# A change to a kernel

A Trainium2 kernel in Tile for eight cores. Each change is traced through the code before it is run; then its result is given, and at the end why.

## The inputs

From the reference program:

~~~python
kernel_name = 'mk_seq_preln_d1_jaxref_r8_f2b9a6'
_drawn_inputs = setup_float32
def setup_float32(seed: int=0):
    np.random.seed(seed)
    _w = jnp.asarray
    def _L0_attn_setup():
        import jax, jax.numpy as jnp
        import numpy as np
        D_MODEL = 256
        N_HEADS = 16
        N_KV = 4
        GROUP = N_HEADS // N_KV
        D_K = D_MODEL // N_HEADS
        D_V = D_MODEL // N_KV
        THETA = 10000.0
        Q_DIM = N_HEADS * D_K
        K_DIM = N_KV * D_K
        V_DIM = N_KV * D_V
        def _apply_rope(t, sin, cos):
            half = t.shape[-1] // 2
            x1, x2 = (t[..., :half], t[..., half:])
            rot = jnp.concatenate([-x2, x1], axis=-1)
            return t * cos + rot * sin
        key = jax.random.key(0)
        k1, k2, k3 = jax.random.split(key, 3)
        x = jax.random.normal(k1, (2, 256, D_MODEL), dtype=jnp.float32)
        W_attn = jax.random.normal(k2, (D_MODEL, Q_DIM + K_DIM + V_DIM), dtype=jnp.float32) * 0.02
        W_out = jax.random.normal(k3, (N_HEADS * D_V, D_MODEL), dtype=jnp.float32) * 0.02
        b_out = jnp.zeros((D_MODEL,), dtype=jnp.float32)
        return {'x': x, 'W_attn': W_attn, 'W_out': W_out, 'b_out': b_out}
    _L0_attn_in = _L0_attn_setup()
    def _L0_ffn_setup():
        import jax, jax.numpy as jnp
        import numpy as np
        EPS = 1e-08
        def _quantize(w):
            gamma = jnp.mean(jnp.abs(w))
            return jnp.clip(jnp.round(w / (gamma + EPS)), -1.0, 1.0)
        def _bitlinear(x, w):
            return jnp.matmul(x, _quantize(w).T)
        key = jax.random.key(0)
        k1, k2, k3, k4 = jax.random.split(key, 4)
        d, h = (256, 704)
        x = jax.random.normal(k1, (4, 256, d), dtype=jnp.float32)
        w1 = jax.random.normal(k2, (h, d), dtype=jnp.float32)
        w2 = jax.random.normal(k3, (h, d), dtype=jnp.float32)
        w3 = jax.random.normal(k4, (d, h), dtype=jnp.float32)
        return {'x': x, 'w1': w1, 'w2': w2, 'w3': w3}
    _L0_ffn_in = _L0_ffn_setup()
    _d = {'L0_attn_x': _L0_attn_in['x'], 'L0_attn_W_attn': _L0_attn_in['W_attn'], 'L0_attn_W_out': _L0_attn_in['W_out'], 'L0_attn_b_out': _L0_attn_in['b_out'], 'L0_ffn_w1': _L0_ffn_in['w1'], 'L0_ffn_w2': _L0_ffn_in['w2'], 'L0_ffn_w3': _L0_ffn_in['w3']}
    _x0 = _d['L0_attn_x']
    _d['L0_attn_x'] = jax.random.normal(jax.random.fold_in(jax.random.key(0), 1), (1, 2048, 256), dtype=_x0.dtype)
    del _x0
    return _d
def setup_float32(seed=0):
    import zlib
    import numpy as np
    out = dict(_drawn_inputs(seed))
    spreads = {'L0_attn_b_out': (0.0, 0.304)}
    factors = {'L0_attn_W_attn': 6.77, 'L0_attn_W_out': 7.555}
    for name, (base, spread) in spreads.items():
        noise = np.random.default_rng([zlib.crc32(name.encode()), seed]).standard_normal(out[name].shape)
        drawn = base * np.exp(spread * noise) if base else spread * noise
        out[name] = jnp.asarray(drawn.astype(out[name].dtype))
    for name, factor in factors.items():
        out[name] = (out[name] * factor).astype(out[name].dtype)
    return out
def setup_inputs():
    return {k: jnp.asarray(v).astype(jnp.bfloat16) for k, v in setup_float32(0).items()}
~~~

## The kernel

This version passes the check below.

~~~python
from collections import deque
import numpy as np
import concourse.bass as bass
from concourse import mybir
F32 = mybir.dt.float32
BF16 = mybir.dt.bfloat16
F16 = mybir.dt.float16
ALU = mybir.AluOpType
ACTF = mybir.ActivationFunctionType
ENG = mybir.EngineType
D = 256
NH = 16
NG = 4
L = 2048
HID = 704
NCORE = 8
CORES = ("core_a", "core_b", "hbm")
HB = 6
GROUPS = [(ph, g) for ph in range(2) for g in (0, 2, 1, 3)]
LEAD = 8
SHIFTED = (4, 5, 6, 7)
FLAG_OK = 34.0 * 128 * NCORE
def input_shard_spec():
    return {
        "L0_attn_x": (None, CORES, None),
        "L0_ffn_w1": (CORES, None),
        "L0_ffn_w2": (CORES, None),
        "L0_ffn_w3": (CORES, None),
    }
def _rope_table():
    inv = 1.0 / 10000.0 ** (np.arange(0, 16, 2, dtype=np.float32) / np.float32(16))
    fr = np.arange(L, dtype=np.float32)[:, None] * inv[None, :].astype(np.float32)
    s, c = np.sin(fr), np.cos(fr)
    return np.concatenate([c, c, -s, s], axis=1).astype(np.float32)
def _ap(view, offset, dims):
    return bass.AP(view.tensor, view.offset + offset, [list(view.ap[0])] + [list(d) for d in dims])
def _exact_path(
    tc, cp, ex, psS, psA, xall, wa, wo, bo, rope_d, ident, identh, nhalf, w1q, w2q, w3q, out
):
    nc = tc.nc
    kT = cp.tile([128, L], F32, name="e_kT")
    vf = cp.tile([128, 16, 4, 65], BF16, name="e_vf")
    identf = cp.tile([128, 128], F32, name="e_identf")
    xv = xall[:].rearrange("p r (t d) -> p (r t) d", t=2)
    rope_n = rope_d[:, :].rearrange("(n p) c -> p n c", p=128)
    out_n = out[0].rearrange("(n p) d -> p n d", p=128)
    nc.vector.tensor_copy(out=identf[:], in_=identh[:])
    nc.vector.memset(vf[:, :, :, 64:65], 1.0)
    def norm(src, name):
        st = ex.tile([128, 6], F32, name="e_st")
        mv = ex.tile([128, 2], F32, name="e_mv")
        ve = ex.tile([128, 1], F32, name="e_ve")
        rs = ex.tile([128, 1], F32, name="e_rs")
        xn = ex.tile([128, D], F16, name="e_xn")
        nc.vector.bn_stats(out=st[:], in_=src)
        nc.vector.bn_aggr(out=mv[:], in_=st[:])
        nc.vector.tensor_scalar(out=ve[:], in0=mv[:, 1:2], scalar1=1e-5, scalar2=None, op0=ALU.add)
        nc.gpsimd.tensor_tensor(out=rs[:], in0=ve[:], in1=nhalf[:], op=ALU.pow)
        nc.vector.tensor_scalar(
            out=xn[:], in0=src, scalar1=mv[:, 0:1], scalar2=rs[:], op0=ALU.subtract, op1=ALU.mult
        )
        p = psA.tile([128, 2, 128], F16, name="e_xT", tag="m")
        for k in range(2):
            nc.tensor.transpose(p[:, k], xn[:, k * 128 : (k + 1) * 128], identh[:])
        xT = ex.tile([128, 2, 128], F16, name="e_xTs")
        nc.vector.tensor_copy(out=xT[:], in_=p[:])
        return xT
    def load(n):
        x = ex.tile([128, D], BF16, name="e_x")
        nc.vector.tensor_copy(out=x[:], in_=xv[:, bass.ds(n, 1)].rearrange("p n d -> p (n d)"))
        rope = ex.tile([128, 32], F32, name="e_rope")
        nc.sync.dma_start(out=rope[:], in_=rope_n[:, bass.ds(n, 1)].rearrange("p n c -> p (n c)"))
        return x, rope
    def rotate(dst, src, rope):
        tmp = ex.tile([128, 4, 16], F32, name="e_tmp")
        cosb = rope[:, 0:16].unsqueeze(1).to_broadcast([128, 4, 16])
        s0 = rope[:, 16:24].unsqueeze(1).to_broadcast([128, 4, 8])
        s1 = rope[:, 24:32].unsqueeze(1).to_broadcast([128, 4, 8])
        nc.vector.memset(dst[:], 0.0)
        nc.vector.tensor_tensor(out=dst[:, :, 0:16], in0=src, in1=cosb, op=ALU.mult)
        nc.vector.tensor_tensor(out=tmp[:, :, 0:8], in0=src[:, :, 8:16], in1=s0, op=ALU.mult)
        nc.vector.tensor_tensor(out=tmp[:, :, 8:16], in0=src[:, :, 0:8], in1=s1, op=ALU.mult)
        nc.vector.tensor_tensor(out=dst[:, :, 0:16], in0=dst[:, :, 0:16], in1=tmp[:], op=ALU.add)
    with tc.For_i(0, 16, 1) as n:
        x, rope = load(n)
        xT = norm(x[:], "k")
        pk = psA.tile([128, 512], F32, name="e_pk", tag="acc0")
        for k in range(2):
            nc.tensor.matmul(pk[:, 0:320], xT[:, k], wa[:, k, 256:576], start=k == 0, stop=k == 1)
        kr = ex.tile([128, 4, 32], F32, name="e_kr")
        rotate(kr, pk[:, 0:64].rearrange("p (g d) -> p g d", d=16), rope)
        pt = psA.tile([128, 128], F32, name="e_kTp", tag="acc1")
        nc.tensor.transpose(pt[:], kr[:].rearrange("p g c -> p (g c)"), identf[:])
        nc.vector.tensor_copy(out=kT[:, bass.ds(n * 128, 128)], in_=pt[:])
        nc.vector.tensor_copy(
            out=vf[:, bass.ds(n, 1), :, 0:64].rearrange("p n g e -> p (n g) e"),
            in_=pk[:, 64:320].rearrange("p (g e) -> p g e", e=64),
        )
    with tc.For_i(0, 16, 1) as n:
        x, rope = load(n)
        xT = norm(x[:], "q")
        pq = psA.tile([128, 512], F32, name="e_pq", tag="acc0")
        for k in range(2):
            nc.tensor.matmul(pq[:, 0:256], xT[:, k], wa[:, k, 0:256], start=k == 0, stop=k == 1)
        qh = pq[:, 0:256].rearrange("p (g j d) -> p j g d", g=4, j=4)
        qT = ex.tile([128, 4, 128], F32, name="e_qT")
        for j in range(4):
            qr = ex.tile([128, 4, 32], F32, name="e_qr")
            rotate(qr, qh[:, j], rope)
            pt = psA.tile([128, 128], F32, name="e_qTp", tag="acc1")
            nc.tensor.transpose(pt[:], qr[:].rearrange("p g c -> p (g c)"), identf[:])
            nc.vector.tensor_copy(out=qT[:, j], in_=pt[:])
        ctx = ex.tile([128, NH, 64], BF16, name="e_ctx")
        for h in range(NH):
            g, j = h // 4, h % 4
            pr = slice(32 * g, 32 * g + 16)
            mx = ex.tile([128, 2], F32, name="e_mx")
            ss = [psS.tile([128, 2, 512], F32, name="S") for _ in range(2)]
            for b in range(4):
                nc.tensor.matmul(
                    ss[b // 2][:, b % 2], qT[pr, j], kT[pr, b * 512 : (b + 1) * 512], start=True, stop=True
                )
            for b in range(2):
                nc.vector.tensor_reduce(
                    out=mx[:, b : b + 1], in_=ss[b][:].rearrange("p a c -> p (a c)"), axis=mybir.AxisListType.X, op=ALU.max
                )
            nm = ex.tile([128, 1], F32, name="e_nm")
            nc.vector.tensor_tensor(out=nm[:], in0=mx[:, 0:1], in1=mx[:, 1:2], op=ALU.max)
            nc.vector.tensor_scalar(out=nm[:], in0=nm[:], scalar1=-0.25, scalar2=None, op0=ALU.mult)
            p = ex.tile([128, L], BF16, name="e_p")
            for b in range(2):
                nc.scalar.activation(
                    out=p[:, b * 1024 : (b + 1) * 1024],
                    in_=ss[b][:].rearrange("p a c -> p (a c)"),
                    func=ACTF.Exp,
                    scale=0.25,
                    bias=nm[:],
                )
            pT = ex.tile([128, 16, 128], BF16, name="e_pT")
            for b in range(2):
                pp = psA.tile([128, 8, 128], BF16, name="e_pTp", tag=f"acc{b}")
                for u in range(8):
                    nc.tensor.transpose(pp[:, u], p[:, (8 * b + u) * 128 : (8 * b + u + 1) * 128], ident[:])
                nc.vector.tensor_copy(out=pT[:, 8 * b : 8 * b + 8], in_=pp[:])
            acc = psA.tile([128, 512], F32, name="e_acc", tag="acc2")
            for u in range(16):
                nc.tensor.matmul(acc[:, 0:65], pT[:, u], vf[:, u, g, :], start=u == 0, stop=u == 15)
            rl = ex.tile([128, 1], F32, name="e_rl")
            nc.vector.reciprocal(out=rl[:], in_=acc[:, 64:65])
            nc.vector.tensor_scalar(out=ctx[:, h], in0=acc[:, 0:64], scalar1=rl[:], scalar2=None, op0=ALU.mult)
        cp_ = psA.tile([128, 8, 128], BF16, name="e_cT", tag="m")
        for b in range(8):
            nc.tensor.transpose(cp_[:, b], ctx[:, 2 * b : 2 * b + 2].rearrange("p h e -> p (h e)"), ident[:])
        cT = ex.tile([128, 8, 128], BF16, name="e_cTs")
        nc.vector.tensor_copy(out=cT[:], in_=cp_[:])
        po = psA.tile([128, 512], F32, name="e_po", tag="acc2")
        for b in range(8):
            nc.tensor.matmul(po[:, 0:256], cT[:, b], wo[:, b], start=b == 0, stop=b == 7)
        y = ex.tile([128, D], F32, name="e_y")
        nc.vector.tensor_tensor(out=y[:], in0=po[:, 0:256], in1=x[:], op=ALU.add)
        nc.vector.tensor_tensor(out=y[:], in0=y[:], in1=bo[:], op=ALU.add)
        yT = norm(y[:], "y")
        hid = ex.tile([128, HB, 128], F16, name="e_hid")
        for b in range(HB):
            pf = psA.tile([128, 2, 128], F32, name="e_pf", tag="acc0")
            for u, wq in enumerate((w1q, w2q)):
                for k in range(2):
                    nc.tensor.matmul(
                        pf[:, u], wq[:, k, b * 128 : b * 128 + 128], yT[:, k], start=k == 0, stop=k == 1
                    )
            th = ex.tile([128, 128], F32, name="e_th")
            nc.scalar.activation(out=th[:], in_=pf[:, 0], func=ACTF.Tanh, scale=0.5)
            nc.vector.scalar_tensor_tensor(
                out=hid[:, b], in0=th[:], scalar=1.0, in1=pf[:, 1], op0=ALU.add, op1=ALU.mult
            )
        p3 = psA.tile([128, 512], F32, name="e_p3", tag="acc1")
        for b in range(HB):
            nc.tensor.matmul(p3[:, 0:256], hid[:, b], w3q[:, b], start=b == 0, stop=b == HB - 1)
        o = ex.tile([128, D], BF16, name="e_o")
        nc.vector.tensor_tensor(out=o[:], in0=p3[:, 0:256], in1=y[:], op=ALU.add)
        nc.sync.dma_start(out=out_n[:, bass.ds(n, 1)].rearrange("p n d -> p (n d)"), in_=o[:])
def kernel(tc, ins, outs):
    nc = tc.nc
    out = outs[0]
    x_d = ins["L0_attn_x"][0]
    wa_d, wo_d, bo_d = ins["L0_attn_W_attn"], ins["L0_attn_W_out"], ins["L0_attn_b_out"]
    w1_d, w2_d, w3_d = ins["L0_ffn_w1"], ins["L0_ffn_w2"], ins["L0_ffn_w3"]
    rope_d = nc.inline_tensor(_rope_table(), name="rope_tab")
    pid_s = nc.sync.partition_id()
    pid_v = nc.vector.partition_id()
    slots = [None] + [nc.vector.snap((pid_v + i) % 8) for i in range(1, 8)]
    with (
        tc.sbuf_pool(name="const", bufs=1) as cp,
        tc.sbuf_pool(name="pt", bufs=4) as ptp,
        tc.sbuf_pool(name="wk", bufs=2) as wk,
        tc.sbuf_pool(name="ex", bufs=1) as ex,
        tc.psum_pool(name="psS", bufs=2) as psS,
        tc.psum_pool(name="psA", bufs=1) as psA,
    ):
        x_sb = [cp.tile([128, D], BF16, name=f"x_sb{t}") for t in range(2)]
        wa = cp.tile([128, 2, 576], BF16, name="wa")
        rope = cp.tile([128, 2, 32], F32, name="rope")
        ropes = [cp.tile([128, 32], F32, name=f"ropes{t}") for t in range(2)]
        ident = cp.tile([128, 128], BF16, name="ident")
        identh = cp.tile([128, 128], F16, name="identh")
        zero = cp.tile([128, 512], BF16, name="zero")
        wo = cp.tile([128, 8, D], BF16, name="wo")
        bo = cp.tile([128, D], BF16, name="bo")
        w1s = cp.tile([88, D], BF16, name="w1s")
        w2s = cp.tile([88, D], BF16, name="w2s")
        w3s = cp.tile([32, HID], BF16, name="w3s")
        xb = cp.tile([128, 2, D], F32, name="xb")
        nhalf = cp.tile([128, 1], F32, name="nhalf")
        onesf = cp.tile([128, 128], F32, name="onesf")
        send = [cp.tile([128, 384], BF16, name=f"send{t}") for t in range(2)]
        recv = [cp.tile([128, 8, 384], BF16, name=f"recv{t}") for t in range(2)]
        kc = [cp.tile([128, 8, 128], F16, name=f"kc{t}") for t in range(2)]
        vc = [cp.tile([128, 8, 4, 65], BF16, name=f"vc{t}") for t in range(2)]
        qzt = [cp.tile([128, 4, 512], F16, name=f"qz{t}") for t in range(2)]
        qz = [[qzt[t][:, g] for g in range(4)] for t in range(2)]
        qT = [cp.tile([128, 512], F16, name=f"qT{t}") for t in range(2)]
        kzt = cp.tile([128, 2, 4, 128], F16, name="kz")
        kz = [[kzt[:, t, g] for g in range(4)] for t in range(2)]
        kcs = cp.tile([64, 8, 2, 128], F16, name="kcs")
        qzs = cp.tile([64, 512], F16, name="qzs")
        xs = cp.tile([128, 2, D], BF16, name="xs")
        xall = cp.tile([128, 8, 2 * D], BF16, name="xall")
        rlall = cp.tile([128, 32], F32, name="rlall")
        okx = cp.tile([128, 2], F32, name="okx")
        fsend = cp.tile([128, 2], F32, name="fsend")
        frecv = cp.tile([128, 8, 2], F32, name="frecv")
        flag = cp.tile([128, 1], mybir.dt.int32, name="flag")
        own_p = {}
        wsend = cp.tile([128, 552], BF16, name="wsend")
        wrecv = cp.tile([128, 8, 552], BF16, name="wrecv")
        w1q = cp.tile([128, 2, HB * 128], BF16, name="w1q")
        w2q = cp.tile([128, 2, HB * 128], BF16, name="w2q")
        w3q = cp.tile([128, HB, D], BF16, name="w3q")
        cT = [cp.tile([128, 8, 128], BF16, name=f"cT{t}") for t in range(2)]
        res = [cp.tile([128, D], BF16, name=f"res{t}") for t in range(2)]
        resr = [cp.tile([128, 8, D], BF16, name=f"resr{t}") for t in range(2)]
        nc.sync.dma_start(out=x_sb[0][:], in_=x_d[0:128, :])
        nc.scalar.dma_start(out=wa[:], in_=wa_d[:, :].rearrange("(k p) n -> p k n", p=128))
        nc.scalar.dma_start(out=x_sb[1][:], in_=x_d[128:256, :])
        nc.sync.dma_start(
            out=rope[:],
            in_=rope_d[:, :].rearrange("(r t p) c -> p r t c", p=128, t=2)[:, bass.ds(pid_s, 1)].rearrange("p r t c -> p (r t) c"),
        )
        nc.sync.dma_start(out=w1s[:], in_=w1_d[:, :])
        nc.sync.dma_start(out=w2s[:], in_=w2_d[:, :])
        nc.sync.dma_start(out=w3s[:], in_=w3_d[:, :])
        nc.sync.dma_start(out=bo[:], in_=bo_d[:].unsqueeze(0).to_broadcast([128, D]))
        nc.sync.dma_start(out=wo[:], in_=wo_d[:, :].rearrange("(b p) n -> p b n", p=128))
        rot = [[cp.tile([128, 640], F16, name=f"rot{t}{n}") for n in range(2)] for t in range(2)]
        cc_ctx = tc.collective(
            replica_groups=[list(range(8))],
            shared_outs=[recv[0][:], recv[1][:], wrecv[:], resr[0][:], resr[1][:], xall[:], frecv[:]],
            sems=11,
        )
        with cc_ctx as cc, tc.manual_schedule(engines={ENG.PE, ENG.Activation, ENG.DVE, ENG.Pool}):
            nc.gpsimd.memset(identh[:], 0.0)
            nc.gpsimd.affine_select(
                out=identh[:], in_=identh[:], compare_op=ALU.not_equal, fill=1.0, base=0, pattern=[[-1, 128]], channel_multiplier=1
            )
            for n in range(2):
                nc.gpsimd.memset(rot[0][n][:].bitcast(F32), 0.0)
            nc.gpsimd.memset(kzt[:].rearrange("p t g c -> p (t g c)").bitcast(F32), 0.0)
            nc.vector.memset(zero[:], 0.0)
            nc.vector.memset(nhalf[:], -0.5)
            nc.scalar.activation(out=wk.tile([128, 1], F32, name="warm")[:], in_=nhalf[:], func=ACTF.Exp)
            nc.vector.memset(onesf[:], 1.0)
            for t in range(2):
                nc.vector.memset(vc[t][:, :, :, 64:65], 1.0)
            def bcast(dst, src, k):
                inc = cc.remote_dma_broadcast_einops(
                    dst.bitcast(mybir.dt.uint16), src.bitcast(mybir.dt.uint16), remote_sem=cc.sems[k], repeat="R p f -> S p R f"
                )
                cc.wait_inc(cc.sems[k], inc, acquire=[dst])
            def warm_pe(n, cols=512):
                w = psS.tile([128, 2, 512], F32, name="S")
                for _ in range(n):
                    nc.tensor.matmul(w[:, 0, 0:cols], zero[:, 0:128], zero[:, 0:cols], start=True, stop=True, skip_group_check=True)
            def rstd(dst, mv):
                ve = wk.tile([128, 1], F32, name="ve")
                nc.vector.tensor_scalar(out=ve[:], in0=mv[:, 1:2], scalar1=1e-5, scalar2=None, op0=ALU.add)
                nc.gpsimd.tensor_tensor(out=dst[:], in0=ve[:], in1=nhalf[:], op=ALU.pow)
            def layernorm_stats(src):
                st = wk.tile([128, 6], F32, name="st")
                mv = wk.tile([128, 2], F32, name="mv")
                rs = wk.tile([128, 1], F32, name="rs")
                nc.vector.bn_stats(out=st[:], in_=src)
                nc.vector.bn_aggr(out=mv[:], in_=st[:])
                rstd(rs, mv)
                return mv, rs
            def front_T(t, xc):
                if t == 0:
                    ps = [psA.tile([128, 128], F16, name="xT", tag=tag)[:] for tag in ("m", "acc2")]
                else:
                    p = psA.tile([128, 2, 128], F16, name="xT", tag="acc2")
                    ps = [p[:, k] for k in range(2)]
                for k in range(2):
                    nc.tensor.transpose(ps[k], xc[:, k * 128 : (k + 1) * 128], identh[:])
                xT = wk.tile([128, 2, 128], F16, name="xTs")
                if t == 0:
                    nc.vector.tensor_copy(out=xT[:, 0], in_=ps[0])
                    nc.scalar.copy(out=xT[:, 1], in_=ps[1])
                else:
                    nc.scalar.copy(out=xT[:], in_=p[:])
                return xT
            def front_q(t, xT):
                pq = psA.tile([128, 512], F32, name="pq", tag=("acc0", "acc2")[t])[:]
                for k in range(2):
                    wq = wa[:, k, 0:256].rearrange("p (g j d) -> p j g d", g=4, j=4)
                    pqq = pq[:, 0:256].rearrange("p (j g d) -> p j g d", g=4, j=4)
                    nc.tensor.matmul(pqq, xT[:, k], wq, start=k == 0, stop=False, skip_group_check=True)
                    nc.tensor.matmul(
                        pq[:, 256:320], xT[:, k], wa[:, k, 256:320], start=False, stop=k == 1, skip_group_check=True
                    )
                return pq
            def front_v(t, xT):
                pv = psA.tile([128, 512], F32, name="pv", tag="acc1")[:]
                for k in range(2):
                    nc.tensor.matmul(pv[:, 0:256], xT[:, k], wa[:, k, 320:576], start=k == 0, stop=k == 1)
                return pv
            def rope_part(t, pq, lo, hi, ops=(0, 1)):
                n = hi - lo
                tab = ropes[t]
                qv = pq[:, 16 * lo : 16 * hi]
                if 0 in ops:
                    nc.vector.tensor_tensor(
                        out=rot[t][0][:, 32 * lo : 32 * hi].rearrange("p (h c) -> p h c", c=32)[:, :, 0:16],
                        in0=qv.rearrange("p (h c) -> p h c", c=16),
                        in1=tab[:, 0:16].unsqueeze(1).to_broadcast([128, n, 16]),
                        op=ALU.mult,
                    )
                if 1 in ops:
                    nc.vector.tensor_tensor(
                        out=_ap(rot[t][1][:, 32 * lo : 32 * hi], 0, [[32, n], [8, 2], [1, 8]]),
                        in0=_ap(qv, 8, [[16, n], [-8, 2], [1, 8]]),
                        in1=_ap(tab[:, 16:32], 0, [[0, n], [8, 2], [1, 8]]),
                        op=ALU.mult,
                    )
            def rot_k(t):
                pk = psA.tile([128, 128], F32, name="pk", tag=("m", "acc0")[t])
                for n in range(2):
                    nc.tensor.matmul(pk[:], rot[t][n][:, 512:640], identh[:], start=n == 0, stop=n == 1)
                    if t == 0 and n == 0:
                        yield
                if t == 0:
                    for g in (0, 2):
                        pr = slice(32 * g, 32 * g + 32)
                        nc.vector.tensor_copy(out=kz[t][g][pr, :], in_=pk[pr, :])
                nc.vector.tensor_copy(out=send[t][:, 0:128].bitcast(F16), in_=pk[:])
                for g in ((1, 3) if t == 0 else (0, 2, 1, 3)):
                    pr = slice(32 * g, 32 * g + 32)
                    eng = nc.gpsimd if t == 1 and g % 2 else nc.vector
                    eng.tensor_copy(out=kz[t][g][pr, :], in_=send[t][pr, 0:128].bitcast(F16))
            def rot_q(t):
                if t == 0:
                    banks = [psS.tile([128, 2, 512], F32, name="S")[:, 0, 0:256] for _ in range(2)]
                else:
                    one = psA.tile([128, 512], F32, name="pqt", tag="m")
                    banks = [one[:, 0:256], one[:, 256:512]]
                for n in range(2):
                    for j in range(4):
                        nc.tensor.matmul(
                            banks[j // 2][:, 128 * (j % 2) : 128 * (j % 2) + 128],
                            rot[t][n][:, 128 * j : 128 * j + 128],
                            identh[:],
                            start=n == 0 and j in ((0, 2) if t == 0 else (0,)),
                            stop=n == 1,
                            skip_group_check=True,
                        )
                    if n == 0:
                        yield
                if t == 0:
                    for u in range(2):
                        nc.scalar.copy(out=qT[0][:, 256 * u : 256 * u + 256], in_=banks[u])
                else:
                    nc.vector.tensor_copy(out=qT[1][:], in_=one[:])
            def fill_qz(t):
                for g in range(4):
                    pr = slice(32 * g, 32 * g + 32)
                    nc.gpsimd.tensor_copy(out=qz[t][g][pr, :], in_=qT[t][pr, :])
            def own_v(t):
                nc.vector.tensor_copy(
                    out=vc[t][:, 0, :, 0:64], in_=send[t][:, 128:384].rearrange("p (g e) -> p g e", e=64)
                )
            def compact():
                for i in range(1, 8):
                    for t in range(2):
                        src = recv[t][:, bass.ds(slots[i], 1)].rearrange("p r f -> p (r f)")
                        nc.vector.tensor_copy(out=kc[t][:, i], in_=src[:, 0:128].bitcast(F16))
                        nc.vector.tensor_copy(
                            out=vc[t][:, i, :, 0:64], in_=src[:, 128:384].rearrange("p (g e) -> p g e", e=64)
                        )
            def shift_side():
                nc.gpsimd.tensor_copy(out=qzs[:], in_=qz[1][3][64:128, :])
                for t in range(2):
                    nc.gpsimd.tensor_copy(out=kcs[:, 4:8, t], in_=kc[t][64:128, 4:8])
            def weights_sums(sel):
                sums = wsend[:, 544:550].bitcast(F32)
                for n, (w, np_) in enumerate(((w1s, 88), (w2s, 88), (w3s, 32))):
                    if n not in sel:
                        continue
                    nc.vector.tensor_reduce(
                        out=sums[0:np_, n : n + 1], in_=w[:], axis=mybir.AxisListType.X, op=ALU.add, apply_absolute_value=True
                    )
            def weights_send():
                p = psA.tile([128, 544], BF16, name="wT", tag="acc2")
                for n, w in enumerate((w1s, w2s)):
                    for k in range(2):
                        o = n * 176 + k * 88
                        nc.tensor.transpose(p[:, o : o + 88], w[:, k * 128 : (k + 1) * 128], ident[0:88, 0:88])
                yield
                for b in range(HB):
                    m = min(128, HID - b * 128)
                    o = 352 + b * 32
                    nc.tensor.transpose(p[0:m, o : o + 32], w3s[:, b * 128 : b * 128 + m], ident[0:32, 0:32])
                nc.vector.tensor_copy(out=wsend[:, 0:512], in_=p[:, 0:512])
                nc.vector.tensor_copy(out=wsend[0:64, 512:544], in_=p[0:64, 512:544])
                bcast(wrecv[:], wsend[:], 2)
            def weights_quant():
                tot = wk.tile([128, 3], F32, name="tot")
                nc.vector.tensor_reduce(
                    out=tot[:],
                    in_=wrecv[:, :, 544:550].bitcast(F32).rearrange("p r c -> p c r"),
                    axis=mybir.AxisListType.X,
                    op=ALU.add,
                )
                yield
                pg = psA.tile([128, 512], F32, name="pg", tag="m")
                nc.tensor.matmul(pg[:, 0:3], onesf[:], tot[:], start=True, stop=True)
                yield
                th = wk.tile([128, 3], F32, name="th")
                nth = wk.tile([128, 3], F32, name="nth")
                inv = 1.0 / float(HID * D)
                nc.vector.tensor_scalar(out=th[:], in0=pg[:, 0:3], scalar1=0.5 * inv, scalar2=0.5e-8, op0=ALU.mult, op1=ALU.add)
                nc.vector.tensor_scalar(out=nth[:], in0=th[:], scalar1=-1.0, scalar2=None, op0=ALU.mult)
                nq = [0]
                def quant(dst, src, n):
                    shape = [128] + list(src.shape[1:])
                    sz = int(np.prod(shape[1:]))
                    parts = []
                    nq[0] += 1
                    for nm, sc, op in (("pos", th, ALU.is_gt), ("neg", nth, ALU.is_lt)):
                        buf = cp.tile([128, 8, 88], BF16, name=f"{nm}{nq[0]}")
                        v = buf[:].rearrange("p a b -> p (a b)")[:, 0:sz].rearrange("p (a b) -> p a b", b=shape[2])
                        if n == 2:
                            nc.vector.tensor_scalar(
                                out=v, in0=src, scalar1=sc[:, n : n + 1], scalar2=0.5, op0=op, op1=ALU.mult
                            )
                        else:
                            nc.vector.tensor_scalar(out=v, in0=src, scalar1=sc[:, n : n + 1], scalar2=None, op0=op)
                        parts.append(v)
                    nc.gpsimd.tensor_tensor(out=dst, in0=parts[0], in1=parts[1], op=ALU.subtract)
                for n, dst in enumerate((w1q, w2q)):
                    for k in range(2):
                        o = n * 176 + k * 88
                        quant(dst[:, k, 0:HID].rearrange("p (r i) -> p r i", i=88), wrecv[:, :, o : o + 88], n)
                        yield
                for b in range(HB):
                    o = 352 + b * 32
                    quant(w3q[:, b].rearrange("p (r i) -> p r i", i=32), wrecv[:, :, o : o + 32], 2)
                    if b % 2:
                        yield
            def emit_S(item, split=False):
                s = psS.tile([128, 2, 512], F32, name="S")
                if item[0] == "own":
                    _, ph, t, half = item
                    w = 256 if split else 512
                    for o in range(0, 512, w):
                        for gg in range(2):
                            nc.tensor.matmul(
                                s[:, gg, o : o + w], kz[t][half + 2 * gg][:], qT[ph][:, o : o + w], start=True, stop=True
                            )
                else:
                    sides = [h[1] // 2 for h in item[1]]
                    if sides == [1, 1] and item[1][1][:2] == (1, 3) and item[1][1][3] in SHIFTED:
                        for u, (ph, g, t, i) in enumerate(item[1]):
                            if u == 0:
                                nc.tensor.matmul(s[:, u], kc[t][64:128, i], qz[ph][g][64:128, :], start=True, stop=True)
                            else:
                                nc.tensor.matmul(s[:, u], kcs[:, i, t], qzs[:], start=True, stop=True)
                        return s
                    for u, (ph, g, t, i) in enumerate(item[1]):
                        pr = slice(64 * sides[u], 64 * sides[u] + 64) if sides[0] != sides[1] else slice(0, 128)
                        nc.tensor.matmul(s[:, u], kc[t][pr, i], qz[ph][g][pr, :], start=True, stop=True)
                return s
            def emit_exp(item, s):
                if item[0] == "own":
                    p = cp.tile([128, 1024], BF16, name="own_p%d%d%d" % item[1:])
                    own_p[item[1:]] = p
                else:
                    p = ptp.tile([128, 1024], BF16, name="P")
                for w in [slice(0, 1024)] if item is not items[-1] else [slice(0, 512), slice(512, 1024)]:
                    nc.scalar.activation(
                        out=p[:, w], in_=s[:].rearrange("p a b -> p (a b)")[:, w], func=ACTF.Exp, scale=0.25
                    )
                return p
            accs, own_done = {}, set()
            def pv4(ph, g, p, off, t, i, last=False):
                first = (ph, g) not in accs
                if first:
                    accs[ph, g] = psA.tile([128, 512], F32, name="acc", tag=f"acc{GROUPS.index((ph, g)) % 3}")
                for j in range(4):
                    nc.tensor.matmul(
                        accs[ph, g][:, j * 65 : j * 65 + 65],
                        p[:, off + j * 128 : off + (j + 1) * 128],
                        vc[t][:, i, g, :],
                        start=first and j == 0,
                        stop=last,
                        skip_group_check=True,
                    )
            def pv_own(ph, g):
                for t in range(2):
                    pv4(ph, g, own_p[ph, t, g % 2], (g // 2) * 512, t, 0)
                    yield 132
                own_done.add((ph, g))
            po_t, held, flag_sender = {}, {}, []
            def send_x():
                for t in range(2):
                    nc.gpsimd.tensor_copy(out=xs[:, t], in_=x_sb[t][:])
                    lo = wk.tile([128, 1], F32, name="oklo")
                    hi = wk.tile([128, 1], F32, name="okhi")
                    nc.gpsimd.tensor_scalar(out=lo[:], in0=rs_x[t][:], scalar1=1e-3, scalar2=None, op0=ALU.is_ge)
                    nc.gpsimd.tensor_scalar(out=hi[:], in0=rs_x[t][:], scalar1=315.9, scalar2=None, op0=ALU.is_le)
                    nc.gpsimd.tensor_tensor(out=okx[:, t : t + 1], in0=lo[:], in1=hi[:], op=ALU.mult)
                bcast(xall[:], xs[:].rearrange("p t d -> p (t d)"), 5)
            def send_flag():
                lo = wk.tile([128, 32], F32, name="rllo")
                hi = wk.tile([128, 32], F32, name="rlhi")
                nc.gpsimd.tensor_scalar(out=lo[:], in0=rlall[:], scalar1=1e-30, scalar2=None, op0=ALU.is_ge)
                nc.gpsimd.tensor_scalar(out=hi[:], in0=rlall[:], scalar1=1e20, scalar2=None, op0=ALU.is_le)
                nc.gpsimd.tensor_tensor(out=lo[:], in0=lo[:], in1=hi[:], op=ALU.mult)
                for w in (16, 8, 4, 2):
                    nc.gpsimd.tensor_tensor(out=lo[:, 0:w], in0=lo[:, 0:w], in1=lo[:, w : 2 * w], op=ALU.add)
                nc.gpsimd.tensor_tensor(out=fsend[:], in0=lo[:, 0:2], in1=okx[:], op=ALU.add)
                yield
                bcast(frecv[:], fsend[:], 6)
            def recv_flag():
                tot = wk.tile([128, 1], F32, name="ftot")
                nc.vector.tensor_reduce(
                    out=tot[:], in_=frecv[:].rearrange("p r c -> p (r c)"), axis=mybir.AxisListType.X, op=ALU.add
                )
                yield
                pf = psA.tile([128, 512], F32, name="pflag", tag="acc1")
                nc.tensor.matmul(pf[:, 0:1], onesf[:], tot[:], start=True, stop=True)
                yield
                nc.vector.tensor_scalar(
                    out=flag[:], in0=pf[:, 0:1], scalar1=FLAG_OK - 0.5, scalar2=None, op0=ALU.is_lt
                )
            def group_ep(ph, g, tail=False):
                av = accs[ph, g][:, 0:260].rearrange("p (h e) -> p h e", e=65)
                rl = rlall[:, 16 * ph + 4 * g : 16 * ph + 4 * g + 4]
                nc.vector.reciprocal(out=rl.unsqueeze(2), in_=av[:, :, 64:65])
                ctx = [wk.tile([128, 2, 64], BF16, name=f"ctx{u}") for u in range(2)]
                for u in range(2):
                    nc.vector.tensor_tensor(
                        out=ctx[u][:],
                        in0=av[:, 2 * u : 2 * u + 2, 0:64],
                        in1=rl[:, 2 * u : 2 * u + 2].unsqueeze(2).to_broadcast([128, 2, 64]),
                        op=ALU.mult,
                    )
                yield
                if tail:
                    flag_sender.append(send_flag())
                    next(flag_sender[0])
                    next(held[0])
                    big = psS.tile([128, 2, 512], F32, name="S")[:].rearrange("p a b -> p (a b)").bitcast(BF16)[:, 0:128]
                    pTs = [big, psA.tile([128, 128], BF16, name="ctxT", tag="acc0")[:]]
                else:
                    pT = psA.tile([128, 2, 128], BF16, name="ctxT", tag=f"acc{GROUPS.index((ph, g)) % 3}")
                    pTs = [pT[:, 0], pT[:, 1]]
                for u in range(2):
                    nc.tensor.transpose(pTs[u], ctx[u][:].rearrange("p h e -> p (h e)"), ident[:])
                if tail:
                    cts = [wk.tile([128, 128], BF16, name=f"cts{u}")[:] for u in range(2)]
                    nc.scalar.copy(out=cts[0], in_=pTs[0])
                    nc.vector.tensor_copy(out=cts[1], in_=pTs[1])
                    next(held[0])
                else:
                    nc.vector.tensor_copy(out=cT[ph][:, 2 * g : 2 * g + 2], in_=pT[:])
                if tail:
                    yield from out_proj(ph, g, cts)
                else:
                    yield 132
                    lhs = {gg: [cT[ph][:, 2 * gg + u] for u in range(2)] for gg in (0, g)}
                    if ph == 0:
                        work.append(out_proj(ph, g, lhs[g]))
                    else:
                        for gg in {0: (), 2: (0, 2), 1: (1,)}[g]:
                            urgent.append(out_proj(ph, gg, lhs[gg]))
            def out_proj(ph, g, lhs):
                yield
                first = g == 0
                if first:
                    po_t[ph] = psA.tile([128, 512], F32, name="po", tag=("m", "acc2")[ph])
                    if ph == 1:
                        nc.tensor.matmul(po_t[ph][:, 0:256], ident[:], x_sb[ph][:], start=True, stop=False, skip_group_check=True)
                        nc.vector.tensor_tensor(out=po_t[ph][:, 0:256], in0=po_t[ph][:, 0:256], in1=bo[:], op=ALU.add)
                        yield 132
                        yield
                for u in range(2):
                    nc.tensor.matmul(
                        po_t[ph][:, 0:256],
                        lhs[u],
                        wo[:, 2 * g + u],
                        start=first and u == 0 and ph == 0,
                        stop=g == 3 and u == 1,
                        skip_group_check=True,
                    )
                    yield 132
                if g == 3 and ph == 0:
                    work.append(ffn(ph))
            def ffn(ph, tail=False):
                if tail:
                    y = po_t[ph][:, 0:256]
                else:
                    y_sb = wk.tile([128, D], F32, name="y")
                    y = y_sb[:]
                    nc.vector.tensor_tensor(out=y, in0=po_t[ph][:, 0:256], in1=xb[:, ph], op=ALU.add)
                mv, rs = layernorm_stats(y)
                if tail:
                    next(held[0])
                yc = wk.tile([128, D], BF16, name="yc")
                dg = wk.tile([128, 128], BF16, name="dg")
                nc.vector.tensor_scalar(out=yc[:], in0=y, scalar1=mv[:, 0:1], scalar2=None, op0=ALU.subtract)
                if tail:
                    next(held[0])
                nc.vector.tensor_scalar(out=dg[:], in0=ident[:], scalar1=rs[:], scalar2=None, op0=ALU.mult)
                if tail:
                    y_sb = wk.tile([128, D], F32, name="y")
                    nc.scalar.copy(out=y_sb[:, 128:256], in_=y[:, 128:256])
                    next(held[0], None)
                    next(flag_sender[0], None)
                    warm_pe(2)
                yield
                yield
                yield
                if tail:
                    py = [psS.tile([128, 2, 512], F32, name="S")[:, 0, 0:128], psA.tile([128, 128], F32, name="yT", tag="m")[:]]
                else:
                    both = psA.tile([128, 2, 128], F32, name="yT", tag="m")
                    py = [both[:, k] for k in range(2)]
                yT = [wk.tile([128, 128], F16, name=f"yT{k}")[:] for k in range(2)]
                for k in range(2):
                    nc.tensor.matmul(py[k], yc[:, k * 128 : (k + 1) * 128], dg[:], start=True, stop=True)
                nc.vector.tensor_copy(out=yT[0], in_=py[0])
                (nc.scalar.copy if tail else nc.vector.tensor_copy)(out=yT[1], in_=py[1])
                yield 132
                yield
                hid = wk.tile([128, HB, 128], F16, name="hid")
                if tail:
                    flag_steps = recv_flag()
                    ffn_tail_hidden(yT, hid)
                    next(flag_steps)
                    yield from ffn_out(ph, hid, y, flag_steps, y_sb)
                    return
                for pr, blocks in enumerate(((0, 1), (2, 3))):
                    pf = psA.tile([128, 4, 128], F32, name="pf", tag="m")[:]
                    for o, _ in enumerate(ffn_mm(pf, yT, blocks)):
                        yield 132
                        if o == 1:
                            yield
                    yield
                    yield
                    if pr == 0:
                        ffn_gate(pf, ffn_tanh(pf, blocks), hid, blocks)
                        yield
                held[ph] = ffn_rest(ph, yT, hid, y, pf)
            def ffn_tail_hidden(yT, hid):
                half, th = {}, {}
                for u, b, tag in ((0, 0, "acc0"), (0, 2, "acc1"), (1, 0, "m"), (0, 4, None), (1, 2, None), (1, 4, "acc0")):
                    if tag:
                        t = psA.tile([128, 4, 128], F32, name="pf", tag=tag)[:, 0:2]
                    else:
                        t = psS.tile([128, 2, 512], F32, name="S")[:, 0, 0:256].rearrange("p (a b) -> p a b", b=128)
                    for c in range(2):
                        for k in range(2):
                            o = (b + c) * 128
                            nc.tensor.matmul(t[:, c], (w1q, w2q)[u][:, k, o : o + 128], yT[k], start=k == 0, stop=k == 1)
                    if u == 0:
                        th[b] = cp.tile([128, 2, 128], BF16, name=f"tanht{b}")
                        nc.scalar.activation(out=th[b][:], in_=t, func=ACTF.Tanh, scale=0.5)
                    else:
                        for o, e in ((0, 2),) if b < 4 else ((0, 1), (1, 2)):
                            nc.vector.scalar_tensor_tensor(
                                out=hid[:, b + o : b + e], in0=th[b][:, o:e], scalar=1.0, in1=t[:, o:e], op0=ALU.add, op1=ALU.mult
                            )
            def ffn_mm(pf, yT, blocks):
                nb = len(blocks)
                for n, wq in enumerate((w1q, w2q)):
                    for u, b in enumerate(blocks):
                        for k in range(2):
                            nc.tensor.matmul(
                                pf[:, nb * n + u], wq[:, k, b * 128 : b * 128 + 128], yT[k], start=k == 0, stop=k == 1
                            )
                        yield
            def ffn_tanh(pf, blocks):
                nb = len(blocks)
                th = wk.tile([128, nb, 128], BF16, name=f"tanh{nb}")
                nc.scalar.activation(out=th[:, 0:nb], in_=pf[:, 0:nb], func=ACTF.Tanh, scale=0.5)
                return th
            def ffn_gate(pf, th, hid, blocks):
                nb, b = len(blocks), blocks[0]
                nc.vector.scalar_tensor_tensor(
                    out=hid[:, b : b + nb], in0=th[:, 0:nb], scalar=1.0, in1=pf[:, nb : 2 * nb], op0=ALU.add, op1=ALU.mult
                )
            def ffn_rest(ph, yT, hid, y, pf2):
                th2 = ffn_tanh(pf2, (2, 3))
                pf = psS.tile([128, 2, 512], F32, name="S")[:, 0].rearrange("p (a b) -> p a b", b=128)
                for _ in ffn_mm(pf, yT, (4, 5)):
                    pass
                th = ffn_tanh(pf, (4, 5))
                ffn_gate(pf2, th2, hid, (2, 3))
                yield
                ffn_gate(pf, th, hid, (4, 5))
                yield
                yield from ffn_out(ph, hid, y, iter(()))
            def ffn_out(ph, hid, y, after, y_sb=None):
                p3 = psA.tile([128, 512], F32, name="p3", tag="m")
                if ph == 0:
                    halves = [(p3[:, 0:256], 0, 256)]
                else:
                    halves = [(y[:, 0:128], 0, 128), (p3[:, 0:128], 128, 256)]
                for b in range(HB):
                    for n, (dst, lo, hi) in enumerate(halves):
                        nc.tensor.matmul(
                            dst,
                            hid[:, b],
                            w3q[:, b, lo:hi],
                            start=b == 0 and (ph == 0 or n == 1),
                            stop=b == HB - 1,
                            skip_group_check=True,
                        )
                next(after, None)
                yield
                if ph == 0:
                    nc.vector.tensor_tensor(out=res[ph][:], in0=p3[:, 0:256], in1=y, op=ALU.add)
                else:
                    nc.scalar.copy(out=res[ph][:, 0:128], in_=y[:, 0:128])
                    nc.vector.tensor_tensor(out=res[ph][:, 128:256], in0=p3[:, 0:128], in1=y_sb[:, 128:256], op=ALU.add)
                next(after, None)
                yield
                dst = out[0].rearrange("(r t p) d -> p t r d", t=2, p=128)[:, ph]
                parts = ((0, 64, 3), (64, 128, 10)) if ph == 0 else ((0, 32, 4), (32, 64, 7), (64, 96, 8), (96, 128, 9))
                for lo, hi, k in parts:
                    bcast(resr[ph][lo:hi], res[ph][lo:hi], k)
                for lo, hi, k in parts:
                    (nc.scalar if k in (7, 9) else nc.sync).dma_start(out=dst[lo:hi], in_=resr[ph][lo:hi])
            items = [("own", ph, t, h) for ph in range(2) for t in range(2) for h in range(2)]
            streams = [
                [(ph, g, t, i) for ph in range(2) for g in side for i in range(1, 8) for t in range(2)]
                for side in ((0, 1), (2, 3))
            ]
            order = streams[0][:LEAD]
            for u, v in zip(streams[0][LEAD:], streams[1]):
                order += [u, v]
            order += streams[1][len(streams[0]) - LEAD :]
            items += [("rem", order[2 * n : 2 * n + 2]) for n in range(len(order) // 2)]
            ss, ps = {}, {}
            warm_pe(6)
            rs_x = [cp.tile([128, 1], F32, name=f"frs{t}") for t in range(2)]
            xcs = []
            for t in range(2):
                st = wk.tile([128, 6], F32, name="fst")
                mv = wk.tile([128, 2], F32, name="fmv")
                xc = wk.tile([128, D], F16, name="xc")
                nc.vector.bn_stats(out=st[:], in_=x_sb[t][:])
                nc.vector.bn_aggr(out=mv[:], in_=st[:])
                nc.vector.tensor_scalar(out=xc[:], in0=x_sb[t][:], scalar1=mv[:, 0:1], scalar2=None, op0=ALU.subtract)
                rstd(rs_x[t], mv)
                nc.gpsimd.tensor_tensor(out=ropes[t][:], in0=rope[:, t], in1=rs_x[t][:].to_broadcast([128, 32]), op=ALU.mult)
                xcs.append(xc)
                if t == 0:
                    xT0 = front_T(0, xc)
            nc.gpsimd.tensor_copy(out=ident[:], in_=identh[:])
            for n in range(2):
                nc.gpsimd.memset(rot[1][n][:].bitcast(F32), 0.0)
            for t in range(2):
                if t == 0:
                    nc.gpsimd.memset(qzt[t][:].rearrange("p g c -> p (g c)").bitcast(F32), 0.0)
            nc.gpsimd.memset(wsend[:].bitcast(F32), 0.0)
            warm_pe(1, 256)
            pq0 = front_q(0, xT0)
            xT1 = front_T(1, xcs[1])
            pv0 = front_v(0, xT0)
            rope_part(0, pq0, 0, 20)
            nc.scalar.activation(out=send[0][:, 128:384], in_=pv0[:, 0:256], func=ACTF.Copy, scale=rs_x[0][:])
            rot_k0, rot_q0 = rot_k(0), rot_q(0)
            next(rot_k0)
            next(rot_q0)
            for _ in rot_k0:
                pass
            for _ in rot_q0:
                pass
            bcast(recv[0][:], send[0][:], 0)
            pq1 = front_q(1, xT1)
            pv1 = front_v(1, xT1)
            nc.scalar.activation(out=send[1][:, 128:384], in_=pv1[:, 0:256], func=ACTF.Copy, scale=rs_x[1][:])
            ss[0] = emit_S(items[0], split=True)
            rope_part(1, pq1, 16, 20)
            rope_part(1, pq1, 0, 16, ops=(0,))
            for _ in rot_k(1):
                pass
            ss[1] = emit_S(items[1])
            rot_q1 = rot_q(1)
            next(rot_q1)
            rope_part(1, pq1, 0, 16, ops=(1,))
            bcast(recv[1][:], send[1][:], 1)
            fill_qz(0)
            nc.gpsimd.memset(qzt[1][:].rearrange("p g c -> p (g c)").bitcast(F32), 0.0)
            for wq in (w1q, w2q):
                nc.gpsimd.memset(wq[:, :, HID : HB * 128], 0.0)
            def after_s3():
                weights_sums((0, 1, 2))
                own_v(0)
                own_v(1)
                nc.gpsimd.tensor_tensor(out=xb[:, 0], in0=x_sb[0][:], in1=bo[:], op=ALU.add)
                fill_qz(1)
                compact()
            work, urgent = deque(), deque()
            credit = [0]
            def advance(queue):
                try:
                    return next(queue[0])
                except StopIteration:
                    queue.popleft()
                    return 0
            def step():
                credit[0] = min(credit[0] + 300, 400)
                for queue in (urgent, work):
                    while queue and credit[0] > 0:
                        cost = advance(queue)
                        if cost is None:
                            break
                        credit[0] -= cost
            for n, it in enumerate(items):
                ps[n] = emit_exp(it, ss.pop(n))
                if n == 1:
                    next(rot_q1, None)
                if n + 2 < len(items):
                    ss[n + 2] = emit_S(items[n + 2])
                if n == 2:
                    after_s3()
                    wsteps = weights_send()
                if n in (3, 4):
                    next(wsteps, None)
                if n == 5:
                    urgent.append(pv_own(0, 0))
                if n == 6:
                    urgent.append(pv_own(0, 2))
                if n == 9:
                    send_x()
                if n == 20:
                    shift_side()
                if n == 12:
                    work.append(weights_quant())
                if it[0] == "rem":
                    p = ps.pop(n)
                    for u, (ph, g, t, i) in enumerate(it[1]):
                        while (ph, g) not in own_done:
                            advance(urgent)
                        end = (t, i) == (1, 7)
                        pv4(ph, g, p, u * 512, t, i, last=end)
                        k = GROUPS.index((ph, g))
                        if (t, i) == (1, 6) and k < 6:
                            urgent.append(pv_own(*GROUPS[k + 2]))
                        if end and k < 7:
                            urgent.append(group_ep(ph, g))
                if n >= 5:
                    step()
            while urgent:
                advance(urgent)
            while work:
                advance(work)
            for _ in group_ep(1, 3, tail=True):
                pass
            for _ in ffn(1, tail=True):
                pass
        unsafe = nc.values_load(flag[0:1, 0:1], min_val=0, max_val=1)
        with tc.If(unsafe != 0, preferred_fallthrough_block=False):
            env = dict(
                cp=cp, ex=ex, psS=psS, psA=psA, xall=xall, wa=wa, wo=wo, bo=bo, rope_d=rope_d, ident=ident,
                identh=identh, nhalf=nhalf, w1q=w1q, w2q=w2q, w3q=w3q, out=out,
            )
            _exact_path(tc, **env)
~~~

## The check

Each version is built for the chip and then run in the instruction-level simulator with its race detector on. The run must end, and the outputs must be finite and agree with the reference within bounds. A version can fail by a data race, a semaphore race, a deadlock, NaN or inf, wrong values, a read of memory that it has not written, or a refusal by the build. The simulator fills memory that was never written with NaN and refuses most reads of bytes that still belong to an earlier tile. Tile gives a tile its slot at its first write; tiles of one tag take their slots in the order in which the code first writes them, while other ready work may be reordered; a deadlock over slots is found when the kernel is built.

## Change 1, to the kernel above

~~~diff
--- before.py
+++ after.py
@@ -865,7 +865,7 @@
                         end = (t, i) == (1, 7)
                         pv4(ph, g, p, u * 512, t, i, last=end)
                         k = GROUPS.index((ph, g))
-                        if (t, i) == (1, 6) and k < 6:
+                        if (t, i) == (1, 4) and k < 6:
                             urgent.append(pv_own(*GROUPS[k + 2]))
                         if end and k < 7:
                             urgent.append(group_ep(ph, g))
~~~

### Trace

1. The diff has one hunk. The trigger that appends `pv_own(*GROUPS[k + 2])` to `urgent` moves from the PV of `(t, i) == (1, 6)` to that of `(1, 4)` in group k, for k < 6. This moves the first write of `accs[GROUPS[k+2]]`, tag `acc{(k+2) % 3}`, in `psA` (bufs=1). No shape, semaphore, operand or name changes.

2. Tag users. GROUPS is 0:(0,0), 1:(0,2), 2:(0,1), 3:(0,3), 4:(1,0), 5:(1,2), 6:(1,1), 7:(1,3). The accumulator of group k+2 shares its tag with group k-1, since they differ by 3. `group_ep` of k-1 also takes that tag: `pT = psA.tile([128, 2, 128], BF16, name="ctxT", tag=f"acc{GROUPS.index((ph, g)) % 3}")`. With one slot the safe first-write order is acc(k-1), ctxT(k-1), acc(k+2). Question: does that order survive the earlier trigger?

3. Positions in `order`. Each group has 14 entries: (1,4) is entry 7, (1,6) is entry 11, (1,7) is entry 13. Stream 0 holds groups 0, 2, 4, 6 and stream 1 holds 1, 3, 5, 7. With LEAD = 8, stream-0 position p ≥ 8 sits at 8 + 2(p-8), and stream-1 position q at 9 + 2q while interleaved.

4. First trip, k=0: (1,4) is at order 7, the second half of rem item 3, n = 11. It appends `pv_own(0, 1)` on acc2. The earlier acc2 user, `wT`, is written at n = 3 and 4 (`next(wsteps, None)`) and copied out there. `own_p` and `own_v` come from n ≤ 7 and n = 2. Nothing later needs acc2 ahead of group 2's accumulator, so this trip closes.

5. k=1: (1,4) is stream-1 position 7, order 23, item 11. Group 0 ends at stream-0 position 13, order 18, item 9. `urgent.append(group_ep(ph, g))` for group 0 therefore precedes `pv_own(0, 3)` on acc0. `advance` runs only `queue[0]` until StopIteration, so the ctxT of group 0 is emitted first. Order kept.

6. k=2: (1,4) is stream-0 position 21, order 34. Group 1 ends at stream-1 position 13, order 35. Both are in rem item 17: u=0 appends `pv_own(1, 0)`, and u=1 then runs the last PV of (0,2) and appends `group_ep(0, 2)`. The old trigger was position 25, order 42, after 35. The queue order is now reversed, and the tag is acc1 for both (4 % 3 = 1 and 1 % 3 = 1).

7. Could the credit or the force loop swap them back? `step` takes `urgent[0]` first, and `while (ph, g) not in own_done: advance(urgent)` also takes the front. Anything queued earlier only precedes both. `pv_own(1, 0)` is emitted whole before `group_ep(0, 2)` starts.

8. What the machine gets: PE carries the own matmuls of acc(1,0), then the transposes of ctxT(0,2), then the remote PV matmuls of (1,0), which start at order 48. PE is listed in `tc.manual_schedule`, so this order is not re-sorted by the scheduler. The first own matmul waits for acc(0,2) to be freed. Its readers are the DVE `reciprocal` and two `tensor_tensor` of `group_ep(0, 2)`, which need no later PE work, so that wait alone can be met.

9. The ctxT(0,2) transpose then needs the single acc1 slot, held by acc(1,0). That tile is freed only after its last accessor, the DVE reads in `group_ep(1, 0)`, which need the PV of order 74. Those matmuls stand behind the transpose on PE, whose matmuls stay in program order by the Trainium skill's TensorE page. The transpose waits for the slot, the slot for the later matmuls, and the matmuls for the transpose: a cycle.

10. Does another slot or bank break it? `psA` has bufs=1 and the tag names one slot; `accs` keeps acc(1,0) live until group 4 ends. Nothing breaks it.

11. Other trips. k=3: (1,4) at order 51, group 2 ends at 46, kept. k=4: (1,4) at order 62, group 3 ends at 63, reversed again on acc0. k=5: order 79 against 74, kept. The fault repeats at k=4.

12. Weighing: the reversed first-write order on acc1 is fixed by the emission, not by timing, so the cycle exists on every schedule and precedes any value check. No new race appears, since slot waits still order the accesses. The forecast is a deadlock over slots, found when the kernel is built.

Verdict before the run: it deadlocks (chance of passing: 4 in 100).

### Result

The version deadlocked.

~~~text
concourse.bass_interp.DeadlockException: Deadlock detected!
Tile ctxT_804 (needed by I-805, InstMatmult from kernel.py::576) is waiting for a slot of tag 'acc1' of pool 'psA' (bufs=1); all of that tag's slots are held by acc_777.
If the tiles on a line above must be live at the same time, raise bufs= for their tag or give some of them another tag.
Core 0, ins I-806, InstMatmult from kernel.py::576 deadlocked waiting for instruction I-805, InstMatmult from kernel.py::576 to start in instruction I-806
Core 0, ins I-807, InstTensorCopy from kernel.py::583 deadlocked waiting for instruction I-805, InstMatmult from kernel.py::576 to complete in instruction I-807
Core 0, ins I-807, InstTensorCopy from kernel.py::583 deadlocked waiting for instruction I-806, InstMatmult from kernel.py::576 to complete in instruction I-807
Core 0, ins I-811, InstMatmult from kernel.py::488 deadlocked waiting for instruction I-806, InstMatmult from kernel.py::576 to start in instruction I-811
Core 0, ins I-812, InstMatmult from kernel.py::488 deadlocked waiting for instruction I-811, InstMatmult from kernel.py::488 to start in instruction I-812
Core 0, ins I-813, InstMatmult from kernel.py::507 deadlocked waiting for instruction I-812, InstMatmult from kernel.py::488 to start in instruction I-813
Core 0, ins I-814, InstMatmult from kernel.py::507 deadlocked waiting for instruction I-813, InstMatmult from kernel.py::507 to start in instruction I-814
Core 0, ins I-815, InstMatmult from kernel.py::507 deadlocked waiting for instruction I-814, InstMatmult from kernel.py::507 to start in instruction I-815
Core 0, ins I-816, InstMatmult from kernel.py::507 deadlocked waiting for instruction I-814, InstMatmult from concourse/kernel
~~~

## Trying a fix

Steps 6 and 9 found this fault. The message's ctxT_804 is the context transpose of group (0, 2). It waits for 'acc1' of 'psA' (bufs=1), held by acc_777, the accumulator of (1, 0). The trigger must follow order 35, and 63 for k=4 (step 11); entry (0, 5) does.

~~~diff
--- before.py
+++ after.py
@@ -866,5 +866,5 @@
                         pv4(ph, g, p, u * 512, t, i, last=end)
                         k = GROUPS.index((ph, g))
-                        if (t, i) == (1, 4) and k < 6:
+                        if (t, i) == (0, 5) and k < 6:
                             urgent.append(pv_own(*GROUPS[k + 2]))
                         if end and k < 7:
~~~

Entry 8 falls at orders 8, 25, 36, 53, 64 and 81 for k = 0 to 5. For k = 1 to 5, group k-1 ends at 18, 35, 46, 63 and 74, so its group_ep is always queued first. The trigger stays three entries ahead of the original (1, 6). Queue margins are one order position at k=2 and k=4, but emission is fixed. Shifted credits could reorder urgent against work, which use different tags; that risk is small. Chance of passing: 94 in 100.

The patched version passed the check.

The run confirms the new trigger for all six k; it was not run on a chip. The patch cures the fault for the check: orders 36 and 64 follow 35 and 63. It gives up one entry of the change's advance of four. At k=0, 1, 3 and 5 that delay was not needed. The trigger is one place to mend, and moving it covers both reversed pairs, but the run does not test the k=4 pair alone.

## Why change 1 failed

The rule comes from the message (one slot, held until release) and the code (`urgent` is run from its front, and PE is listed in `tc.manual_schedule`): with `bufs=1` and PE in fixed order, the first writes of a tag must be queued as accumulator, ctxT, next accumulator. Before the change, the trigger's position alone protected these lines: at `(1, 6)` it fell at order 42 for k=2 and at order 70 for k=4, after the ends at 35 and 63.

On a chip. The build stops while the instructions are being ordered, so no program exists and nothing reaches a chip.

The trace in hindsight. Steps 6 and 9 decided it, and both hold. Recounted: 42 for the old trigger at k=2, 46 against 51 at k=3, 62 against 63 at k=4, 74 against 79 at k=5. The result settles that the single `acc1` slot is the blocked one. The second reversal named, at k=4 on `acc0`, was not met by a run on its own; the patched version does not have it, since its trigger falls at order 64, after 63. Which groups the two tiles of the message belong to is not printed, but only the k=2 pair is reversed on `acc1`, so they are those that the trace names.

To carry over. When a trigger that queues the first write of a tile moves earlier, compute its position against every earlier tile of the same single-slot tag, here the ctxT of the group three before, since an engine in fixed order cannot step past the blocked one.
